# Top-2 routed expert feed-forward with LoRA over a top-k mask

A Trainium2 kernel in raw Bass, and a series of changes to it. Each change is traced through the code, then its result is given.

For each of four batches the kernel builds a 1024-row mask from `x`, stores it to DRAM, scores its rows and routes them into `T` = 23 tiles of 128 rows. Per tile, Pool gathers mask rows into `xg`, TensorE transposes them and runs `first_layer`, ScalarE applies Silu, and Vector's `gate` forms `g_full` and its fp16 parts in `g_parts`. TensorE then transposes those parts and runs `second_layer` into `pc`, ScalarE scales the result into one of two `y` slots, and Pool's `put_out` scatters it to DRAM. The engines run software-pipelined loops over the same tile index and fit the next batch's mask work between the tile steps. Counting semaphores such as `g_ready`, `gt_turned`, `gt_ready`, `y_done`, `y_ready` and `put` order every buffer's reuse across engines, and drains order dependent Vector steps.

## The inputs

The reference program's inputs, by name, type and shape:

~~~text
x: float32 [4, 1024, 1024]
fside_BxSx1_0: float32 [4, 1024, 1]
cond_2048: float32 [4, 1024]
L0_ffn_G: float32 [1024, 8]
L0_ffn_gate_w: float32 [8, 128, 1024]
L0_ffn_up_w: float32 [8, 128, 1024]
L0_ffn_down_w: float32 [8, 1024, 128]
L0_ffn_lora_A: float32 [8, 16, 1024]
L0_ffn_lora_B: float32 [8, 1024, 16]
~~~

## The kernel

This version passes the check below. Parts that the changes do not touch are left out, as marked.

~~~python
from contextlib import ExitStack
import concourse.bass as bass
from concourse import mybir
ALU = mybir.AluOpType
ACT = mybir.ActivationFunctionType
AX = mybir.AxisListType
F32 = mybir.dt.float32
F16 = mybir.dt.float16
BF16 = mybir.dt.bfloat16
I32 = mybir.dt.int32
U32 = mybir.dt.uint32
P = 128
QUAD = 32
K_TOP = 10240
DVE_COLS = 3072
GUESS = 7.17
SLOPE = 1.3 / 1.92
TINY_SQUARE = 2.0 ** -80
HALF_BIAS = float(127 * 2 ** 22 + 2 ** 22)
TWICE_BIAS = float(254 * 2 ** 23)
TO_WHOLE = 1.5 * 2.0 ** 23
RANGE = 2.0 ** 14
LIFT = 2.0 ** 4
LOWEST_BITS = -8388609
EXPONENT = 0x7F800000
SKIP = 4096.0
AIM = 28.0
BESIDE = 1.0 + 2.0 ** -21
def build(nc, x, side, cond, G, gate_w, up_w, down_w, lora_A, lora_B, out):
    B, S, H = x.shape
    E, F, _ = gate_w.shape
    R = lora_A.shape[1]
    C = S // P
    HT = H // P
    ROLES = 2
    Q = C * ROLES
    PARTS = 3
    VALS = 5
    NV = C * S
    ACT_COLS = NV - DVE_COLS
    COUNTS = 3
    DVE_CUTS = tuple(range(0, DVE_COLS + 1, S))
    ACT_CUTS = tuple(range(DVE_COLS, NV + 1, ACT_COLS // 4))
    DP, AP = len(DVE_CUTS) - 1, len(ACT_CUTS) - 1
    DVE_COUNTS = COUNTS * DP + 3
    ACT_COUNTS = COUNTS * AP
    SUMS = COUNTS + 3
    NEAR = 4
    BELOW_ORDER = (3, 0, 4, 1, 5, 2, 6, 7)
    OWN = DVE_COLS // S
    T = S * ROLES // P + E - 1
    N1 = 2 * F + R
    NG = F + R
    UP_AT, L_AT = F, 2 * F
    L_HI = F + R
    G_AT = L_HI + 2 * R
    NP = G_AT + F + R
    HALF = H // 2
    NX, NY = 3, 2
    PIECES, NC = 2 * C, 2
    assert F == P and E * R == P and E == 8 and C == 8 and B == 4
    SCALE_AT = {(0, 0): 0, (0, 1): 1, (0, 2): 2, (1, 0): 3, (1, 1): 4, (1, 2): 5, (2, 0): 6, (2, 1): 7}
    SIDE_SUM_AT = (1, 3)
    DIAG_AT = 3
    AIM_AT = {(2, 2): 1, (5, 1): 2, (8, 0): 3, (10, 1): 4}
    DVE_COUNT_AT = {(3, 1): (1, 0), (3, 2): (1, 1), (4, 0): (1, 2), (5, 2): (2, 0), (6, 0): (2, 1),
                    (6, 1): (2, 2), (8, 0): (3, 0), (8, 1): (3, 1), (8, 2): (3, 2)}
    ACT_COUNT_AT = {(3, 1): (1, 0), (3, 2): (1, 1), (3, 3): (1, 2), (4, 1): (1, 3), (5, 3): (2, 0),
                    (6, 1): (2, 1), (6, 2): (2, 2), (6, 3): (2, 3), (8, 2): (3, 0), (8, 3): (3, 1),
                    (9, 1): (3, 2), (9, 2): (3, 3)}
    SUM_AT = {(5, 0): 1, (7, 2): 2, (10, 0): 3}
    BELOW_AT = {10: (0, 2), 11: (4,), 12: (6, 7)}
    DVE_BELOW_AT = {(10, 1): 1, (11, 1): 3, (12, 1): 5}
    BEST_AT = {(10, 2): 0, (11, 0): 1, (11, 2): 2, (12, 0): 3, (12, 2): 4, (13, 0): 5, (13, 1): 6, (13, 2): 7}
    NEAREST_AT, NEAREST_SPREAD_AT = (14, 1), (14, 3)
    RANK_AT = {(15, 0): (0, 1), (15, 1): (2, 3)}
    PICK_AT, PICK_SUM_AT = (15, 2), (16, 0)
    MASK_AT = {(16, 1): (0, 1), (16, 2): (2, 3), (17, 0): (4, 5), (17, 1): (6, 7)}
    MASK_SUM_AT = (18, 1)
    CHECK_AT = (18, 2)
    TURN_AT = {(18, 3): 0, (19, 0): 1, (19, 3): 2, (20, 0): 3, (20, 3): 4, (21, 0): 5, (21, 3): 6, (22, 0): 7}
    STORE_MT_AT = {(18, 3): 0, (19, 0): 1, (19, 3): 2, (20, 0): 3, (20, 3): 4, (21, 0): 5, (21, 3): 6, (22, 0): 7}
    MAX_AT = {(19, 2): 0, (20, 0): 1, (20, 1): 2, (20, 2): 3, (21, 0): 4, (21, 2): 5, (22, 0): 6, (22, 2): 7}
    PIECE_AT = {**{j + 1: j for j in range(9)}, **{j + 4: j for j in range(9, PIECES)}}
    PIECES_FIRST = 14
    with ExitStack() as ctx:
        def sb(name, shape, dt):
            return ctx.enter_context(nc.sbuf_tensor(name, shape, dt))
        def ps(name, shape, dt=F32):
            return ctx.enter_context(nc.psum_tensor(name, shape, dt))
        def sem(name):
            return ctx.enter_context(nc.semaphore(name))
        w1 = sb("w1", [P, E, HT, 2, N1], F16)
        wd = sb("wd", [P, E, 2, H], F16)
        lb = sb("lb", [P, E, H], F16)
        v = sb("v", [P, C, S], F32)
        mask = sb("mask", [P, NV], F16)
        t_row = sb("t_row", [P, S], F32)
        xg = sb("xg", [P, NX, H], F16)
        xt = sb("xt", [P, 2, HT, P], F16)
        s_act = sb("s_act", [P, 2, NG], F32)
        g_full = sb("g_full", [P, 2, NG], F32)
        g_parts = sb("g_parts", [P, 2, NP], F16)
        gt = sb("gt", [P, 2, 3, P], F16)
        y = sb("y", [P, NY, H], F32)
        piece = sb("piece", [P, NC, 3, HALF], F32)
        gr_parts = sb("gr_parts", [P, HT, PARTS, E], BF16)
        ident = sb("ident", [P, P], F16)
        ones = sb("ones", [P, P], F32)
        minus_half = sb("minus_half", [P, P], F32)
        ones16 = sb("ones16", [P, P], F16)
        before = sb("before", [P, P], F16)
        slot_no = sb("slot_no", [P, P], F16)
        where = sb("where", [P, 2, 5, T], F32)
        small = sb("small", [P, 352], F32)
        v_flat = v[:, :, :].rearrange("p c s -> p (c s)")
        mt = t_row[:, :].bitcast(F16).rearrange("p (i t k) -> p i t k", i=2, t=HT)
        w1_raw = w1[:, :, :, :, :].rearrange("p e t q n -> p e (t q n)")
        raw_gate = [w1_raw[:, e, 0:2 * H].bitcast(F32) for e in range(E)]
        raw_up = [w1_raw[:, e, 2 * H:4 * H].bitcast(F32) for e in range(E)]
        raw_down = [wd[:, e, :, :].rearrange("p q h -> p (q h)").bitcast(F32) for e in range(E)]
        spare = piece[:, :, :, :].rearrange("p i k h -> p (i k h)")
        raw_A = spare[:, 0:H]
        flat_B = spare[:, H:2 * H]
        raw_B = flat_B.rearrange("p (e j r) -> p e j r", e=E, j=HT)
        ident32 = spare[:, 2 * H:2 * H + P]
        g_raw = spare[:, 2 * H + P:2 * H + P + HT * E].rearrange("p (a e) -> p a e", a=HT)
        g_rest = spare[:, 2 * H + 2 * P:2 * H + 2 * P + HT * E].rearrange("p (a e) -> p a e", a=HT)
        slot_int = spare[:, 2 * H + 3 * P:2 * H + 4 * P]
        unused = xt[:, 0, :, :].rearrange("p t k -> p (t k)").bitcast(BF16)
        parts_B = y[:, :, :].rearrange("p i h -> p (i h)").bitcast(F16)
        B_COLS = 3 * R
        parts_of_B = parts_B[:, 0:E * HT * B_COLS].rearrange("p (g n) -> p g n", n=B_COLS)
        norm_rows = g_full[:, :, :].rearrange("p i n -> p (i n)")[:, 0:2 * P].rearrange("p (k n) -> p k n", k=2)
        pairs_of = lambda c: mask[:, c * S:(c + 2) * S].bitcast(F32)
        places_below = (t_row[:, :], pairs_of(0), pairs_of(OWN))
        below = [places_below[i] for i in (0, 1, 0, 1, 2, 1, 0, 2)]
        diagonals = mask[:, 2 * S:3 * S].bitcast(F32).rearrange("p (j n) -> p j n", j=NEAR)
        unread = [mask[:, j * NEAR * P:(j + 1) * NEAR * P] for j in range(NEAR)]
        eq_slot = mask[:, 0:Q * P].rearrange("p (q k) -> p q k", q=Q)
        at = Q * P
        eq_tile = mask[:, at:at + Q * T].rearrange("p (q j) -> p q j", q=Q)
        at += Q * T
        table = mask[:, at:at + Q * T * VALS].rearrange("p (q j n) -> p q j n", q=Q, j=T)
        at += Q * T * VALS
        vals = mask[:, at:at + Q * VALS].rearrange("p (c r n) -> p c r n", c=C, r=ROLES)
        at += Q * VALS
        chosen = mask[:, at:at + Q * E].rearrange("p (c r e) -> p c r e", c=C, r=ROLES)
        at += Q * E
        both = mask[:, at:at + (C + 1) * E].rearrange("p (c e) -> p c e", c=C + 1)
        at += (C + 1) * E
        at += at % 2
        free = [at]
        def temp(n, dt=F32):
            free[0] += 2 * n
            assert free[0] <= NV
            return mask[:, free[0] - 2 * n:free[0]].bitcast(dt)
# ... lines 158 to 170 left out
        def cell(n=1):
            cells[0] += n
            assert cells[0] <= 352
            return small[:, cells[0] - n:cells[0]]
# ... lines 175 to 193 left out
        def table_of(n, i, dt=F32):
            return where[:, n % 2, i, :].bitcast(dt)
        mask_row = [table_of(n, 0, I32) for n in range(B)]
        put_row = [table_of(n, 1, I32) for n in range(B)]
        g_scale = [table_of(n, 2) for n in range(B)]
        y_scale = [table_of(n, 3) for n in range(B)]
        expert = [table_of(n, 4, I32) for n in range(B)]
# ... lines 201 to 205 left out
        whole = lambda b: b[:, :, :].rearrange("p a b -> p (a b)").rearrange("p (t k) -> p t k", t=HT)
        blocks = lambda b: b.bitcast(F16).rearrange("p (t k) -> p t k", t=HT)
        blocks_of = lambda b: b[:, :, :].rearrange("p a b -> p (a b)").bitcast(F16).rearrange(
            "p (e j k) -> p e j k", e=2, j=HT)
        l1 = [pa[:, i, 0:N1] for i in range(2)]
        xt_ps = blocks(pb[:, 0, :])
        gt_ps = blocks(pb[:, 1, :])[:, 0:3, :]
        mt_ps = blocks(pd[:, :])
        spread_ps = pd[:, 0:NEAR * P]
# ... lines 215 to 220 left out
        mask_rows = [nc.dram_tensor(f"mask_rows{i}", [S, H], F16, kind="Internal").ap() for i in range(2)]
        put_rows = [nc.dram_tensor(f"put_rows{i}", [ROLES * S, H], F32, kind="Internal").ap() for i in range(2)]
# ... lines 223 to 253 left out
        xt_turned, xt_ready, l1_done, silu_done = (
            sem(n) for n in ("xt_turned", "xt_ready", "l1_done", "silu_done"))
        g_ready, gt_turned, gt_ready, y_done, y_ready = (
            sem(n) for n in ("g_ready", "gt_turned", "gt_ready", "y_done", "y_ready"))
        x_rows = x.rearrange("b (p c) h -> b p c h", c=C)
        out_rows = out.rearrange("b (p c) h -> b p c h", c=C)
# ... lines 260 to 267 left out
        def tile(n, i):
            return T * n + i
        block = ctx.enter_context(nc.Block())
        @block.sync
        def _(sp):
            def load_x(n):
                for c in range(C):
                    sp.dma_start(v[:, c, :], x_rows[n][:, c, :]).then_inc(x_landed[c], 16)
            def load_side(n):
                sp.dma_start(side_t, side_rows[n]).then_inc(side_landed, 16)
            def load_t(n):
                sp.dma_start(t_row[:, :], cond[n].partition_broadcast(P)).then_inc(t_landed, 16)
# ... lines 280 to 294 left out
            def wait_put(n):
                for i in range(NY):
                    sp.wait_ge(put[i], 16 * len(range(i, T * (n + 1), NY)))
            def load_piece(n, j):
                u = PIECES * n + j
                at, c, half = u % NC, j // 2, j % 2
                cols = slice(half * HALF, (half + 1) * HALF)
                if u >= NC:
                    sp.wait_ge(piece_stored[at], 16 * (u // NC))
                sp.dma_start(piece[:, at, 0, :], x_rows[n][:, c, cols]).then_inc(piece_landed[at], 16)
                for r in range(ROLES):
                    sp.dma_start(piece[:, at, 1 + r, :],
                                 put_roles[n % 2][r][:, c, cols]).then_inc(piece_landed[at], 16)
            def store_piece(n, j):
                u = PIECES * n + j
                c, half = j // 2, j % 2
                sp.wait_ge(summed_piece, u + 1)
                sp.dma_start(out_rows[n][:, c, half * HALF:(half + 1) * HALF],
                             piece[:, u % NC, 0, :]).then_inc(piece_stored[u % NC], 16)
# ... lines 314 to 359 left out
        def _(pool):
            nc.gpsimd.memset(ones[:, :], 1.0)
            nc.gpsimd.memset(ones16[:, :], 1.0)
            nc.gpsimd.memset(ident[:, :], 0.0)
            nc.gpsimd.memset(ident32, 0.0)
            nc.gpsimd.memset(before[:, :], 1.0)
# ... lines 366 to 371 left out
            pool.drain()
            for eye in (ident[:, :], ident32):
                nc.gpsimd.affine_select(out=eye, in_=eye, compare_op=ALU.not_equal, fill=1.0, base=0,
                                        pattern=[[-1, P]], channel_multiplier=1)
# ... lines 376 to 389 left out
            def diagonal(n):
                pool.wait_ge(v_scaled, C * (n + 1))
                own = bass.AP(v, 0, [[C * S, P], [S + 1, C], [C, P]])
                nc.gpsimd.affine_select(out=own, in_=own, compare_op=ALU.not_equal, fill=lowest,
                                        base=0, pattern=[[0, C], [-1, P]],
                                        channel_multiplier=1).then_inc(diag_done, 1)
            def below_third(n, q):
                c = BELOW_ORDER[q]
                if q == 0:
                    pool.wait_ge(summed, SUMS * n + COUNTS + 1)
                elif q == 4:
                    pool.wait_ge(below_ready, (C - OWN) * n + 2)
                else:
                    pool.wait_ge(best_taken, C * n + {2: 1, 6: 3, 7: 5}[q])
                nc.gpsimd.tensor_tensor(below[q], v[:, c, :], mask[:, c * S:(c + 1) * S],
                                        ALU.mult).then_inc(below_ready, 1)
# ... lines 406 to 408 left out
            for k in range(PARTS):
                nc.gpsimd.tensor_copy(gr_parts[:, :, k, :], rest_of)
                pool.drain()
                if k < PARTS - 1:
                    nc.gpsimd.tensor_tensor(g_rest, rest_of, gr_parts[:, :, k, :], ALU.subtract)
                    pool.drain()
                    rest_of = g_rest
# ... lines 416 to 423 left out
            nc.gpsimd.tensor_tensor(parts_of_B[:, :, 2 * R:3 * R], flat_B.rearrange("p (g r) -> p g r", r=R),
                                    parts_of_B[:, :, 0:R], ALU.subtract)
            pool.drain()
            pool.sem_inc(b_cut, 1)
            def gather(n, i):
                g = tile(n, i)
                if g >= NX:
                    pool.wait_ge(xt_turned, g - NX + 1)
                pool.indirect_dma_start(
                    out=xg[:, g % NX, :], out_offset=None, in_=mask_rows[n % 2],
                    in_offset=bass.IndirectOffsetOnAxis(ap=mask_row[n][:, i:i + 1], axis=0),
                    bounds_check=S - 1, oob_is_err=False).then_inc(gathered[g % NX], 16)
            def put_out(n, i):
                g = tile(n, i)
                pool.wait_ge(y_ready, 2 * (g + 1))
                pool.indirect_dma_start(
                    out=put_rows[n % 2], out_offset=bass.IndirectOffsetOnAxis(ap=put_row[n][:, i:i + 1], axis=0),
                    in_=y[:, g % NY, :], in_offset=None,
                    bounds_check=ROLES * S - 1, oob_is_err=False).then_inc(put[g % NY], 16)
            def sum_piece(n, j):
                u = PIECES * n + j
                at = u % NC
                pool.wait_ge(piece_landed[at], 48 * (u // NC + 1))
                nc.gpsimd.tensor_tensor(piece[:, at, 0, :], piece[:, at, 0, :], piece[:, at, 1, :],
                                        ALU.add).then_inc(half_summed, 1)
                pool.wait_ge(half_summed, u + 1)
                nc.gpsimd.tensor_tensor(piece[:, at, 0, :], piece[:, at, 0, :], piece[:, at, 2, :],
                                        ALU.add).then_inc(summed_piece, 1)
            for n in range(B):
                pool.wait_ge(routed, n + 1)
                pool.wait_ge(mask_stored, 16 * (n + 1))
                for i in range(NX):
                    gather(n, i)
                if n >= 2:
                    pool.wait_ge(summed_piece, PIECES * (n - 1))
                for i in range(T):
                    if i == DIAG_AT and n + 1 < B:
                        diagonal(n + 1)
                    if i + NX < T:
                        gather(n, i + NX)
                    if i >= 3:
                        put_out(n, i - 3)
                    if n + 1 < B and i in BELOW_AT:
                        for q in BELOW_AT[i]:
                            below_third(n + 1, q)
                    if n > 0 and i in PIECE_AT:
                        sum_piece(n - 1, PIECE_AT[i])
                for i in range(T - 3, T):
                    put_out(n, i)
        @block.tensor
        def _(pe):
            pe.wait_ge(consts_ready, 1)
            def sum_one(n, k, at):
                pe.wait_ge(dve_counted, DVE_COUNTS * n + at)
                pe.matmul(total, ones[:, :], one_cnt, start=True, stop=True).then_inc(summed, 1)
            def sum_side(n):
                sum_one(n, 0, 1)
            def sum_count(n, k):
                pe.wait_ge(dve_counted, DVE_COUNTS * n + 1 + DP * k)
                pe.matmul(totals[:, 0:DP], ones[:, :], dve_cnt, start=True, stop=True)
                pe.wait_ge(act_counted, ACT_COUNTS * n + AP * k)
                pe.matmul(totals[:, DP:DP + AP], minus_half[:, :], act_cnt, start=True, stop=True).then_inc(summed, 1)
            def sum_pick(n):
                sum_one(n, COUNTS + 1, 1 + DP * COUNTS + 1)
            def sum_mask(n):
                sum_one(n, COUNTS + 2, 1 + DP * COUNTS + 2)
            def spread_nearest(n):
                pe.wait_ge(nearest_ready, n + 1)
                pe.matmul(spread_ps, ones[:, :], diagonals.rearrange("p j n -> p (j n)"),
                          start=True, stop=True).then_inc(nearest_spread, 1)
            def spread_norms():
                pe.wait_ge(norms_ready, 1)
                pe.matmul(pd[:, 0:2 * P], ones[:, :], norm_rows.rearrange("p k n -> p (k n)"),
                          start=True, stop=True).then_inc(norms_spread, 1)
            def turn_expert(e):
                pe.wait_ge(w_landed[e], 48)
                for i, (raw, bank) in enumerate(((raw_gate[e], pa), (raw_up[e], pb), (raw_down[e], pc))):
                    if e > 0:
                        pe.wait_ge(lo_cut, 3 * (e - 1) + i + 1)
                    for t in range(HT):
                        last = pe.transpose(whole(bank)[:, t, :], raw[:, t * P:(t + 1) * P], ident32)
                    last.then_inc(w_turned, 1)
            def turn_lora():
                pe.wait_ge(lo_cut, 3 * E - 2)
                pe.wait_ge(a_landed, 16)
                for t in range(HT):
                    last = pe.transpose(whole(pa)[:, t, :], raw_A[:, t * P:(t + 1) * P], ident32)
                last.then_inc(a_turned, 1)
                pe.wait_ge(b_cut, 1)
                for k in range(E // 2):
# ... lines 514 to 520 left out
                    for q in range(2 * HT):
                        at = (2 * HT * k + q) * B_COLS
                        last = pe.transpose(bank[:, q // HT, q % HT, :], parts_B[:, at:at + P], ident[:, :])
                    last.then_inc(b_turned, 1)
            def turn_mask(n, c):
                pe.wait_ge(mask_ready, n + 1)
                if n > 0 or c > 0:
                    pe.wait_ge(mt_ready, C * n + c)
                for t in range(HT):
                    last = pe.transpose(mt_ps[:, t, :], mask[:, c * S + t * P:c * S + (t + 1) * P],
                                        ident[:, :])
                last.then_inc(mask_turned, 1)
            def score(n, c):
                pe.wait_ge(mt_ready, C * n + c + 1)
                for t in range(HT):
                    last = pe.matmul(pm[:, c * PARTS * E:(c + 1) * PARTS * E], mt[:, c % 2, t, :],
                                     gr_parts[:, t, :, :].rearrange("p k e -> p (k e)"),
                                     start=(t == 0), stop=(t == HT - 1))
                if c == C - 1:
                    last.then_inc(scores_ready, 1)
            def rank(n):
                pe.wait_ge(chosen_ready, n + 1)
                flat = both.rearrange("p c e -> p (c e)")
                pe.matmul(ranks.rearrange("p c e -> p (c e)"), before[:, :], flat, start=True, stop=False)
                for c in range(C):
                    last = pe.matmul(ranks[:, c + 1:C + 1, :], ones16[:, :],
                                     both[:, c:c + 1, :].to_broadcast([P, C - c, E]),
                                     start=False, stop=(c == C - 1))
                last.then_inc(ranked, 1)
            def place_slots(n):
                pe.wait_ge(table_ready, n + 1)
                for q in range(Q):
                    last = pe.matmul(slots_ps.rearrange("p j n -> p (j n)"), eq_slot[:, q, :],
                                     table[:, q, :, :].rearrange("p j n -> p (j n)"),
                                     start=(q == 0), stop=(q == Q - 1))
                last.then_inc(slots_ready, 1)
            def turn_x(n, i):
                g = tile(n, i)
                pe.wait_ge(gathered[g % NX], 16 * (g // NX + 1))
                if g > 0:
                    pe.wait_ge(xt_ready, g)
                for t in range(HT):
                    last = pe.transpose(xt_ps[:, t, :], xg[:, g % NX, t * P:(t + 1) * P], ident[:, :])
                last.then_inc(xt_turned, 1)
            def load_expert(n, i):
                return pe.value_load(expert[n][0:1, i:i + 1], min_val=0, max_val=E - 1)
            def first_layer(n, i, e):
                g = tile(n, i)
                pe.wait_ge(xt_ready, g + 1)
                if g >= 2:
                    pe.wait_ge(g_ready, g - 1)
                for t in range(HT):
                    for k in range(2):
                        last = pe.matmul(l1[g % 2], xt[:, g % 2, t, :],
                                         w1[:, bass.ds(e, 1), t, k, :].rearrange("p o n -> p (o n)"),
                                         start=(t == 0 and k == 0), stop=(t == HT - 1 and k == 1))
                last.then_inc(l1_done, 1)
            def turn_g(n, i):
                g = tile(n, i)
                pe.wait_ge(g_ready, g + 1)
                if g > 0:
                    pe.wait_ge(gt_ready, g)
                for k, at in enumerate((G_AT, 0, F)):
                    last = pe.transpose(gt_ps[:, k, :], g_parts[:, g % 2, at:at + P], ident[:, :])
                last.then_inc(gt_turned, 1)
            def second_layer(n, i, e):
                g = tile(n, i)
                pe.wait_ge(gt_ready, g + 1)
                for half in range(2):
                    cols = slice(half * HALF, (half + 1) * HALF)
                    if g > 0:
                        pe.wait_ge(y_ready, 2 * (g - 1) + half + 1)
                    high, low, lora = (gt[:, g % 2, k, :] for k in range(3))
                    own = lambda w: w.rearrange("p o h -> p (o h)")
                    pe.matmul(pc[:, half, :], high, own(wd[:, bass.ds(e, 1), 0, cols]), start=True, stop=False)
                    pe.matmul(pc[:, half, :], high, own(wd[:, bass.ds(e, 1), 1, cols]), start=False, stop=False)
                    pe.matmul(pc[:, half, :], low, own(wd[:, bass.ds(e, 1), 0, cols]), start=False, stop=False)
                    pe.matmul(pc[:, half, :], lora, own(lb[:, bass.ds(e, 1), cols]),
                              start=False, stop=True).then_inc(y_done, 1)
            turn_expert(0)
            sum_side(0)
# ... lines 602 to 621 left out
            for n in range(B):
                pe.wait_ge(routed, n + 1)
                turn_x(n, 0)
                turn_x(n, 1)
                experts = {}
                more = n + 1 < B
                def between(i, spot):
                    if not more:
                        return
                    if (i, spot) == SIDE_SUM_AT:
                        sum_side(n + 1)
                    if (i, spot) in SUM_AT:
                        sum_count(n + 1, SUM_AT[i, spot])
                    if (i, spot) == NEAREST_SPREAD_AT:
                        spread_nearest(n + 1)
                    if (i, spot) == PICK_SUM_AT:
                        sum_pick(n + 1)
                    if (i, spot) == MASK_SUM_AT:
                        sum_mask(n + 1)
                    if (i, spot) in TURN_AT:
                        c = TURN_AT[i, spot]
                        turn_mask(n + 1, c)
                        if c > 0:
                            score(n + 1, c - 1)
                for i in range(T):
                    experts[i] = load_expert(n, i)
                    first_layer(n, i, experts[i])
                    between(i, 0)
                    if i + 2 < T:
                        turn_x(n, i + 2)
                    between(i, 1)
                    if i >= 1:
                        turn_g(n, i - 1)
                    between(i, 2)
                    if i >= 2:
                        second_layer(n, i - 2, experts[i - 2])
                    between(i, 3)
                if more:
                    score(n + 1, C - 1)
                turn_g(n, T - 1)
                second_layer(n, T - 2, experts[T - 2])
                if more:
                    rank(n + 1)
                second_layer(n, T - 1, experts[T - 1])
                if more:
                    place_slots(n + 1)
        @block.scalar
        def _(act):
            def exponential(n, c):
                act.wait_ge(max_ready, C * n + c + 1)
                nc.scalar.activation(v[:, c, :], v[:, c, :], ACT.Exp, bias=neg_max[:, c:c + 1],
                                     accum_out=row_sum[:, c:c + 1]).then_inc(exp_done, 1)
            def count(n, k, p):
                if p == 0:
                    if k == 1:
                        act.wait_ge(diag_done, n + 1)
                    act.wait_ge(threshold_ready, COUNTS * n + k)
# ... lines 679 to 681 left out
            def square(landed, amount, raw, k, done):
                act.wait_ge(landed, amount)
                if done:
                    act.wait_ge(squared, done)
                nc.scalar.activation(unused, raw, ACT.Square,
                                     accum_out=squares[:, k:k + 1]).then_inc(squared, 1)
# ... lines 688 to 701 left out
            def store_lora(k):
                act.wait_ge(b_turned, k + 1)
                nc.scalar.activation(
                    lb[0:B_COLS, 2 * k:2 * k + 2, :].rearrange("p e (j k) -> p e j k", j=HT),
                    lora_ps[(k + 1) % 3][0:B_COLS, :, :, :], ACT.Copy).then_inc(b_stored, 1)
            def store_mt(n, c):
                act.wait_ge(mask_turned, C * n + c + 1)
                nc.scalar.activation(mt[:, c % 2, :, :], mt_ps, ACT.Copy).then_inc(mt_ready, 1)
            def store_xt(n, i):
                g = tile(n, i)
                act.wait_ge(xt_turned, g + 1)
                if g >= 2:
                    act.wait_ge(l1_done, g - 1)
                nc.scalar.activation(xt[:, g % 2, :, :], xt_ps, ACT.Copy).then_inc(xt_ready, 1)
            def silu(n, i):
                g = tile(n, i)
                act.wait_ge(l1_done, g + 1)
                nc.scalar.activation(s_act[:, g % 2, 0:F], l1[g % 2][:, 0:F], ACT.Silu,
                                     scale=d1).then_inc(silu_done, 1)
            def store_y(n, i, half):
                g = tile(n, i)
                act.wait_ge(y_done, 2 * g + half + 1)
                if g >= NY and half == 0:
                    act.wait_ge(put[g % NY], 16 * (g // NY))
                nc.scalar.activation(y[:, g % NY, half * HALF:(half + 1) * HALF], pc[:, half, :], ACT.Copy,
                                     scale=y_scale[n][:, i:i + 1]).then_inc(y_ready, 1)
            def square_expert(e):
                square(w_landed[e], 48, raw_gate[e], 2 * e, 3 * e + 2)
                square(w_landed[e], 48, raw_up[e], 2 * e + 1, 3 * e + 3)
                square(w_landed[e], 48, raw_down[e], 2 * E + 1 + e, 3 * e + 4)
            def counts(n, k):
                for p in range(AP):
                    count(n, k, p)
# ... lines 735 to 755 left out
            def probabilities(n):
                act.wait_ge(logits_ready, n + 1)
                nc.scalar.activation(prob, logits, ACT.Exp).then_inc(probs_ready, 1)
# ... lines 759 to 763 left out
                exponential(1, c)
            for n in range(B):
                more = n + 1 < B
                def between(i, spot):
                    if more and (i, spot) in ACT_COUNT_AT:
                        k, p = ACT_COUNT_AT[i, spot]
                        count(n + 1, k, p)
                    if more and (i, spot) in STORE_MT_AT:
                        store_mt(n + 1, STORE_MT_AT[i, spot])
                store_xt(n, 0)
                store_xt(n, 1)
                for i in range(T):
                    silu(n, i)
                    between(i, 0)
                    if i + 2 < T:
                        store_xt(n, i + 2)
                    between(i, 1)
                    if i >= 2:
                        store_y(n, i - 2, 0)
                    between(i, 2)
                    if i >= 2:
                        store_y(n, i - 2, 1)
                    between(i, 3)
                store_y(n, T - 2, 0)
                store_y(n, T - 2, 1)
                if more:
                    probabilities(n + 1)
                store_y(n, T - 1, 0)
                store_y(n, T - 1, 1)
                if n + 2 < B:
                    for c in range(C):
                        exponential(n + 2, c)
        @block.vector
        def _(dve):
            V = nc.vector
            def maximum(n, c):
                dve.wait_ge(x_landed[c], 16 * (n + 1))
                V.tensor_reduce(neg_max[:, c:c + 1], v[:, c, :], AX.X, ALU.max,
                                negate=True).then_inc(max_ready, 1)
            def side_sum(n):
                dve.wait_ge(side_landed, 16 * (n + 1))
# ... lines 805 to 820 left out
            LACK = P * ACT_COLS / 2 - float(K_TOP)
            def aim(n, k):
# ... lines 823 to 841 left out
                elif k == 3:
                    V.tensor_scalar(miss_2, raw_miss, LACK, None, ALU.add)
                    V.tensor_scalar(miss_aim, raw_miss, LACK + AIM, None, ALU.add)
                    V.tensor_tensor(t_step, t_at[1], t_at[0], ALU.subtract)
                    dve.drain()
                    V.tensor_tensor(miss_step, miss_1, miss_2, ALU.subtract)
                    V.tensor_tensor(reach, t_step, miss_aim, ALU.mult)
                    dve.drain()
# ... lines 850 to 866 left out
            def below_third(n, q):
                c = BELOW_ORDER[q]
                if q == 1:
                    dve.wait_ge(summed, SUMS * n + COUNTS + 1)
                else:
                    dve.wait_ge(best_taken, C * n + q - 1)
                V.scalar_tensor_tensor(below[q], v[:, c, :], t_at[COUNTS - 1], v[:, c, :],
                                       ALU.is_lt, ALU.mult)
                dve.drain()
            def take_best(n, q):
                if BELOW_ORDER[q] >= OWN:
                    dve.wait_ge(below_ready, (C - OWN) * n + sum(c >= OWN for c in BELOW_ORDER[:q + 1]))
                V.max(best[:, 8 * q:8 * (q + 1)], below[q]).then_inc(best_taken, 1)
            def nearest_below(n):
                dve.drain()
                V.max(nearest, best)
                dve.drain()
                V.tensor_tensor(diagonals, ident[:, :].unsqueeze(1).to_broadcast([P, NEAR, P]),
                                nearest[:, 0:NEAR].unsqueeze(2).to_broadcast([P, NEAR, P]),
                                ALU.mult).then_inc(nearest_ready, 1)
# ... lines 887 to 925 left out
            def general_mask(n):
# ... lines 927 to 972 left out
                dve.drain()
                V.tensor_tensor(tab[:, 0:P], tab[:, P:2 * P], ident[:, :], ALU.mult)
                dve.drain()
                V.tensor_reduce(quota, tab[:, 0:P], AX.X, ALU.add)
                dve.drain()
                V.tensor_tensor(quota, eq_cnt, quota, ALU.subtract)
                dve.drain()
                V.tensor_tensor(quota, quota, gt_all, ALU.subtract)
                dve.drain()
                V.tensor_scalar(quota, quota, float(K_TOP), None, ALU.add)
# ... lines 983 to 1004 left out
            def cut_low(e):
                for i, (bank, high, low) in enumerate((
# ... lines 1007 to 1011 left out
                    V.scalar_tensor_tensor(low, whole(bank), s2 if i == 2 else s1, high, ALU.mult,
                                           ALU.subtract).then_inc(lo_cut, 1)
            def cut_lora_low():
                dve.wait_ge(a_high, 1)
                V.scalar_tensor_tensor(xt[:, 1, :, :], whole(pa), s1, xt[:, 0, :, :], ALU.mult,
                                       ALU.subtract).then_inc(a_low, 1)
                dve.drain()
                V.tensor_copy(w1[:, :, :, 1, L_AT:L_AT + R],
                              xt[:, 1, :, :].rearrange("p t (e r) -> p e t r", e=E)).then_inc(lora_ready, 1)
            def largest_norms():
# ... lines 1022 to 1024 left out
                dve.drain()
                V.tensor_tensor(norm_rows, ident[:, :].unsqueeze(1).to_broadcast([P, 2, P]),
                                norms.unsqueeze(2).to_broadcast([P, 2, P]), ALU.mult).then_inc(norms_ready, 1)
            def make_scales():
# ... lines 1029 to 1052 left out
            def choose(n):
# ... lines 1054 to 1063 left out
                V.tensor_tensor(logits, logits, top8[:, :, 0:1].to_broadcast([P, C, E]),
                                ALU.subtract).then_inc(logits_ready, 1)
                number = expert_no.unsqueeze(1).to_broadcast([P, C, E])
                for r in range(ROLES):
# ... lines 1068 to 1073 left out
            def weigh(n):
# ... lines 1075 to 1093 left out
                for k in range(PARTS):
                    V.tensor_copy(vals[:, :, :, 1 + k], pair)
                    if k < PARTS - 1:
                        dve.drain()
                        V.tensor_tensor(pair, pair, vals[:, :, :, 1 + k], ALU.subtract)
                        dve.drain()
                for r in range(ROLES):
# ... lines 1101 to 1145 left out
            def take_slots(n):
                dve.wait_ge(slots_ready, n + 1)
                pair = slots_ps[:, :, 0]
                V.tensor_scalar(none_here, pair, 0.0, SKIP, ALU.is_equal, ALU.mult)
                V.tensor_scalar(second_here, pair, float(S), -float(S), ALU.is_gt, ALU.mult)
                V.tensor_reduce(y_scale[n], slots_ps[:, :, 1:1 + PARTS], AX.X, ALU.add)
                V.tensor_scalar(g_scale[n], slots_ps[:, :, 4], one_scale, None, ALU.mult)
                dve.drain()
                V.tensor_scalar(y_scale[n], y_scale[n], y_unscale, None, ALU.mult)
                V.scalar_tensor_tensor(none_here, none_here, -1.0, pair, ALU.add, ALU.add)
                dve.drain()
                V.tensor_copy(put_row[n], none_here)
                V.tensor_tensor(mask_row[n], none_here, second_here, ALU.add)
                dve.drain()
                dve.sem_inc(routed, 1)
            def gate(n, i):
                g = tile(n, i)
                dve.wait_ge(silu_done, g + 1)
                if g >= 2:
                    dve.wait_ge(gt_turned, g - 1)
                V.scalar_tensor_tensor(g_full[:, g % 2, :], l1[g % 2][:, F:N1], g_scale[n][:, i:i + 1],
                                       s_act[:, g % 2, :], ALU.mult, ALU.mult)
                V.scalar_tensor_tensor(g_parts[:, g % 2, G_AT:NP], l1[g % 2][:, F:N1],
                                       g_scale[n][:, i:i + 1], s_act[:, g % 2, :], ALU.mult, ALU.mult)
                V.tensor_scalar(g_parts[:, g % 2, L_HI:G_AT].rearrange("p (k r) -> p k r", k=2),
                                l1[g % 2][:, L_AT:N1].unsqueeze(1).to_broadcast([P, 2, R]),
                                g_scale[n][:, i:i + 1], None, ALU.mult)
                dve.drain()
                V.tensor_tensor(g_parts[:, g % 2, 0:F + R], g_full[:, g % 2, :],
                                g_parts[:, g % 2, G_AT:NP], ALU.subtract).then_inc(g_ready, 1)
            def store_gt(n, i):
                g = tile(n, i)
                dve.wait_ge(gt_turned, g + 1)
                if g >= 2:
                    dve.wait_ge(y_done, 2 * (g - 1))
                V.tensor_copy(gt[:, g % 2, :, :], gt_ps).then_inc(gt_ready, 1)
            def route(n):
                choose(n)
                weigh(n)
                place_pairs(n)
                fill_table(n)
                take_slots(n)
            for c in range(C):
                maximum(0, c)
            side_sum(0)
            for c in range(C):
                scale_rows(0, c)
# ... lines 1193 to 1218 left out
            for n in range(B):
                more = n + 1 < B
                def between(i, spot):
                    here = (i, spot)
                    if not more:
                        return
                    if here == (0, 0):
                        side_sum(n + 1)
                    if here in SCALE_AT:
                        scale_rows(n + 1, SCALE_AT[here])
                    if here in AIM_AT:
                        aim(n + 1, AIM_AT[here])
                    if here in DVE_COUNT_AT:
                        k, p = DVE_COUNT_AT[here]
                        count(n + 1, k, p)
                    if here in DVE_BELOW_AT:
                        below_third(n + 1, DVE_BELOW_AT[here])
                    if here in BEST_AT:
                        take_best(n + 1, BEST_AT[here])
                    if here == NEAREST_AT:
                        nearest_below(n + 1)
                    if here in RANK_AT:
                        rank_nearest(n + 1, RANK_AT[here])
                    if here == PICK_AT:
                        pick(n + 1)
                    if here in MASK_AT:
                        make_mask(n + 1, MASK_AT[here])
                    if here == CHECK_AT:
                        check_mask(n + 1)
                    if n + 2 < B and here in MAX_AT:
                        maximum(n + 2, MAX_AT[here])
                for i in range(T):
                    between(i, 0)
                    gate(n, i)
                    between(i, 1)
                    if i >= 1:
                        store_gt(n, i - 1)
                    between(i, 2)
                store_gt(n, T - 1)
                if more:
                    route(n + 1)
            for c in range(C):
                dve.wait_ge(last_x_landed[c], 16)
                dve.wait_ge(rows_landed[c], 32)
                for r in range(ROLES):
                    last = V.tensor_tensor(v[:, c, :], v[:, c, :], last_put[c][r], ALU.add)
                    if r + 1 < ROLES:
                        dve.drain()
                last.then_inc(last_summed, 1)
_INS = ['x', 'fside_BxSx1_0', 'cond_2048', 'L0_ffn_G', 'L0_ffn_gate_w', 'L0_ffn_up_w',
        'L0_ffn_down_w', 'L0_ffn_lora_A', 'L0_ffn_lora_B']
_OUTS = [((4, 1024, 1024), 'float32')]
def kernel(**inputs):
    import numpy as _np
    import concourse.bacc as _bacc
    from concourse import mybir as _mybir
# ... lines 1275 to 1277 left out
    for name in _INS:
        a = _np.ascontiguousarray(inputs[name])
        arrays[f"in_{name}_dram"] = a
        args.append(nc.dram_tensor(f"in_{name}_dram", a.shape, _mybir.dt.from_np(a.dtype),
                                   kind="ExternalInput").ap())
    for i, (shape, dtype) in enumerate(_OUTS):
        dt = _mybir.dt.from_np(_np.dtype(dtype))
        args.append(nc.dram_tensor(f"out_{i}_dram", shape, dt, kind="ExternalOutput").ap())
# ... lines 1286 to 1289 left out
~~~

## The check

Each version is built for the chip and then run in the instruction-level simulator with its race detector on. The run must end, and the outputs must be finite and agree with the reference within bounds. A version can fail by a data race (a PSUM bank conflict among them), a semaphore race, a deadlock, NaN or inf, wrong values, a read of memory that it has not written, or a refusal by the build. The simulator fills memory that was never written with NaN and refuses most reads of bytes that still belong to an earlier tile.

## Change 1, to the kernel above

~~~diff
--- before.py
+++ after.py
@@ -56,6 +56,7 @@
     G_AT = L_HI + 2 * R
     NP = G_AT + F + R
     HALF = H // 2
+    NG_PARTS = 3
     NX, NY = 3, 2
     PIECES, NC = 2 * C, 2
     assert F == P and E * R == P and E == 8 and C == 8 and B == 4
@@ -99,8 +100,8 @@
         xg = sb("xg", [P, NX, H], F16)
         xt = sb("xt", [P, 2, HT, P], F16)
         s_act = sb("s_act", [P, 2, NG], F32)
-        g_full = sb("g_full", [P, 2, NG], F32)
-        g_parts = sb("g_parts", [P, 2, NP], F16)
+        g_full = sb("g_full", [P, NG], F32)
+        g_parts = sb("g_parts", [P, NG_PARTS, NP], F16)
         gt = sb("gt", [P, 2, 3, P], F16)
         y = sb("y", [P, NY, H], F32)
         piece = sb("piece", [P, NC, 3, HALF], F32)
@@ -131,7 +132,7 @@
         parts_B = y[:, :, :].rearrange("p i h -> p (i h)").bitcast(F16)
         B_COLS = 3 * R
         parts_of_B = parts_B[:, 0:E * HT * B_COLS].rearrange("p (g n) -> p g n", n=B_COLS)
-        norm_rows = g_full[:, :, :].rearrange("p i n -> p (i n)")[:, 0:2 * P].rearrange("p (k n) -> p k n", k=2)
+        norm_rows = g_parts[:, :, :].rearrange("p i n -> p (i n)").bitcast(F32)[:, 0:2 * P].rearrange("p (k n) -> p k n", k=2)
         pairs_of = lambda c: mask[:, c * S:(c + 2) * S].bitcast(F32)
         places_below = (t_row[:, :], pairs_of(0), pairs_of(OWN))
         below = [places_below[i] for i in (0, 1, 0, 1, 2, 1, 0, 2)]
@@ -461,14 +462,14 @@
                         diagonal(n + 1)
                     if i + NX < T:
                         gather(n, i + NX)
-                    if i >= 3:
-                        put_out(n, i - 3)
+                    if i >= 4:
+                        put_out(n, i - 4)
                     if n + 1 < B and i in BELOW_AT:
                         for q in BELOW_AT[i]:
                             below_third(n + 1, q)
                     if n > 0 and i in PIECE_AT:
                         sum_piece(n - 1, PIECE_AT[i])
-                for i in range(T - 3, T):
+                for i in range(T - 4, T):
                     put_out(n, i)
         @block.tensor
         def _(pe):
@@ -581,7 +582,7 @@
                 if g > 0:
                     pe.wait_ge(gt_ready, g)
                 for k, at in enumerate((G_AT, 0, F)):
-                    last = pe.transpose(gt_ps[:, k, :], g_parts[:, g % 2, at:at + P], ident[:, :])
+                    last = pe.transpose(gt_ps[:, k, :], g_parts[:, g % NG_PARTS, at:at + P], ident[:, :])
                 last.then_inc(gt_turned, 1)
             def second_layer(n, i, e):
                 g = tile(n, i)
@@ -650,14 +651,16 @@
                     if i + 2 < T:
                         turn_x(n, i + 2)
                     between(i, 1)
-                    if i >= 1:
-                        turn_g(n, i - 1)
+                    if i >= 2:
+                        turn_g(n, i - 2)
                     between(i, 2)
-                    if i >= 2:
-                        second_layer(n, i - 2, experts[i - 2])
+                    if i >= 3:
+                        second_layer(n, i - 3, experts[i - 3])
                     between(i, 3)
                 if more:
                     score(n + 1, C - 1)
+                turn_g(n, T - 2)
+                second_layer(n, T - 3, experts[T - 3])
                 turn_g(n, T - 1)
                 second_layer(n, T - 2, experts[T - 2])
                 if more:
@@ -778,12 +781,14 @@
                     if i + 2 < T:
                         store_xt(n, i + 2)
                     between(i, 1)
-                    if i >= 2:
-                        store_y(n, i - 2, 0)
+                    if i >= 3:
+                        store_y(n, i - 3, 0)
                     between(i, 2)
-                    if i >= 2:
-                        store_y(n, i - 2, 1)
+                    if i >= 3:
+                        store_y(n, i - 3, 1)
                     between(i, 3)
+                store_y(n, T - 3, 0)
+                store_y(n, T - 3, 1)
                 store_y(n, T - 2, 0)
                 store_y(n, T - 2, 1)
                 if more:
@@ -1161,18 +1166,18 @@
             def gate(n, i):
                 g = tile(n, i)
                 dve.wait_ge(silu_done, g + 1)
-                if g >= 2:
-                    dve.wait_ge(gt_turned, g - 1)
-                V.scalar_tensor_tensor(g_full[:, g % 2, :], l1[g % 2][:, F:N1], g_scale[n][:, i:i + 1],
+                if g >= NG_PARTS:
+                    dve.wait_ge(gt_turned, g - NG_PARTS + 1)
+                V.scalar_tensor_tensor(g_full[:, :], l1[g % 2][:, F:N1], g_scale[n][:, i:i + 1],
                                        s_act[:, g % 2, :], ALU.mult, ALU.mult)
-                V.scalar_tensor_tensor(g_parts[:, g % 2, G_AT:NP], l1[g % 2][:, F:N1],
+                V.scalar_tensor_tensor(g_parts[:, g % NG_PARTS, G_AT:NP], l1[g % 2][:, F:N1],
                                        g_scale[n][:, i:i + 1], s_act[:, g % 2, :], ALU.mult, ALU.mult)
-                V.tensor_scalar(g_parts[:, g % 2, L_HI:G_AT].rearrange("p (k r) -> p k r", k=2),
+                V.tensor_scalar(g_parts[:, g % NG_PARTS, L_HI:G_AT].rearrange("p (k r) -> p k r", k=2),
                                 l1[g % 2][:, L_AT:N1].unsqueeze(1).to_broadcast([P, 2, R]),
                                 g_scale[n][:, i:i + 1], None, ALU.mult)
                 dve.drain()
-                V.tensor_tensor(g_parts[:, g % 2, 0:F + R], g_full[:, g % 2, :],
-                                g_parts[:, g % 2, G_AT:NP], ALU.subtract).then_inc(g_ready, 1)
+                V.tensor_tensor(g_parts[:, g % NG_PARTS, 0:F + R], g_full[:, :],
+                                g_parts[:, g % NG_PARTS, G_AT:NP], ALU.subtract).then_inc(g_ready, 1)
             def store_gt(n, i):
                 g = tile(n, i)
                 dve.wait_ge(gt_turned, g + 1)
@@ -1251,9 +1256,10 @@
                     between(i, 0)
                     gate(n, i)
                     between(i, 1)
-                    if i >= 1:
-                        store_gt(n, i - 1)
+                    if i >= 2:
+                        store_gt(n, i - 2)
                     between(i, 2)
+                store_gt(n, T - 2)
                 store_gt(n, T - 1)
                 if more:
                     route(n + 1)
~~~

It runs `turn_g`, `second_layer`, `store_gt`, `store_y` and `put_out` one tile later, makes `g_parts` three deep and `g_full` single, and moves `norm_rows` into `g_parts`. Two things are to be checked: whether every cross-engine wait can still be met with the later calls and their tails, and whether `gate`'s write of `g_full` is ordered after the previous tile's subtract has read it.

At pass i TensorE needs `store_gt` of tile i-3 for both `turn_g(n, i - 2)` and `second_layer(n, i - 3, experts[i - 3])`, and `store_y` of i-4 for the latter. Vector and ScalarE issue these in pass i-1, from TensorE results of pass i-1 or earlier. `put_out(n, i - 4)` needs that same `store_y`. The tails run the tiles that are left, up to T-1, in order, so these waits can be met.

`g_full` is one buffer of 144 columns. `gate` reads it in its last instruction, the `ALU.subtract`, and the next `gate` writes it in its first. The `dve.drain()` stands before the subtract.

In batch 3 `between` does nothing. Tile 70's write follows tile 69's subtract directly. Its `silu_done` wait leads to `first_layer`, which waited for `g_ready` at 69: subtracts 0 to 68. `gt_turned` at 68 covers tiles 0 to 67. The Trainium skill's VectorE page lets an instruction that is not held start before earlier ones finish; with every operand at partition 0, this one is not held. The write races with the read. The first such pair is tiles 0 and 1 of batch 0: tile 1's `gate` has only its `silu_done` wait, the `first_layer` behind it waits for no `g_ready`, and only `scale_rows` calls, whose lines are left out, come between the two gates.

Verdict: it fails with a data race.

Result: the version failed with a data race.

~~~text
RaceCondition: Single-core race (core 0)
WRITE(g_full) without proper synchronization with prior op READ(g_full) which is DVE instruction #211, but this WRITE is only synchronized with DVE instructions through #210.
Prior Instruction I-21405 : DVE TensorTensor out=[dt.float16@g_parts_set:[[960, 128], [1, 144]]] in=[dt.float32@g_full_set:[[144, 128], [1, 144]], dt.float16@g_parts_set+176:[[960, 128], [1, 144]]] op=AluOpType.subtract  update:S[g_ready]++1
[cut]
~~~

## Change 2, to the kernel above

~~~diff
--- before.py
+++ after.py
@@ -56,6 +56,7 @@
     G_AT = L_HI + 2 * R
     NP = G_AT + F + R
     HALF = H // 2
+    NG_PARTS = 3
     NX, NY = 3, 2
     PIECES, NC = 2 * C, 2
     assert F == P and E * R == P and E == 8 and C == 8 and B == 4
@@ -99,8 +100,8 @@
         xg = sb("xg", [P, NX, H], F16)
         xt = sb("xt", [P, 2, HT, P], F16)
         s_act = sb("s_act", [P, 2, NG], F32)
-        g_full = sb("g_full", [P, 2, NG], F32)
-        g_parts = sb("g_parts", [P, 2, NP], F16)
+        g_full = sb("g_full", [P, NG], F32)
+        g_parts = sb("g_parts", [P, NG_PARTS, NP], F16)
         gt = sb("gt", [P, 2, 3, P], F16)
         y = sb("y", [P, NY, H], F32)
         piece = sb("piece", [P, NC, 3, HALF], F32)
@@ -131,7 +132,7 @@
         parts_B = y[:, :, :].rearrange("p i h -> p (i h)").bitcast(F16)
         B_COLS = 3 * R
         parts_of_B = parts_B[:, 0:E * HT * B_COLS].rearrange("p (g n) -> p g n", n=B_COLS)
-        norm_rows = g_full[:, :, :].rearrange("p i n -> p (i n)")[:, 0:2 * P].rearrange("p (k n) -> p k n", k=2)
+        norm_rows = g_parts[:, :, :].rearrange("p i n -> p (i n)").bitcast(F32)[:, 0:2 * P].rearrange("p (k n) -> p k n", k=2)
         pairs_of = lambda c: mask[:, c * S:(c + 2) * S].bitcast(F32)
         places_below = (t_row[:, :], pairs_of(0), pairs_of(OWN))
         below = [places_below[i] for i in (0, 1, 0, 1, 2, 1, 0, 2)]
@@ -461,14 +462,14 @@
                         diagonal(n + 1)
                     if i + NX < T:
                         gather(n, i + NX)
-                    if i >= 3:
-                        put_out(n, i - 3)
+                    if i >= 4:
+                        put_out(n, i - 4)
                     if n + 1 < B and i in BELOW_AT:
                         for q in BELOW_AT[i]:
                             below_third(n + 1, q)
                     if n > 0 and i in PIECE_AT:
                         sum_piece(n - 1, PIECE_AT[i])
-                for i in range(T - 3, T):
+                for i in range(T - 4, T):
                     put_out(n, i)
         @block.tensor
         def _(pe):
@@ -581,7 +582,7 @@
                 if g > 0:
                     pe.wait_ge(gt_ready, g)
                 for k, at in enumerate((G_AT, 0, F)):
-                    last = pe.transpose(gt_ps[:, k, :], g_parts[:, g % 2, at:at + P], ident[:, :])
+                    last = pe.transpose(gt_ps[:, k, :], g_parts[:, g % NG_PARTS, at:at + P], ident[:, :])
                 last.then_inc(gt_turned, 1)
             def second_layer(n, i, e):
                 g = tile(n, i)
@@ -778,12 +779,14 @@
                     if i + 2 < T:
                         store_xt(n, i + 2)
                     between(i, 1)
-                    if i >= 2:
-                        store_y(n, i - 2, 0)
+                    if i >= 3:
+                        store_y(n, i - 3, 0)
                     between(i, 2)
-                    if i >= 2:
-                        store_y(n, i - 2, 1)
+                    if i >= 3:
+                        store_y(n, i - 3, 1)
                     between(i, 3)
+                store_y(n, T - 3, 0)
+                store_y(n, T - 3, 1)
                 store_y(n, T - 2, 0)
                 store_y(n, T - 2, 1)
                 if more:
@@ -1160,19 +1163,21 @@
                 dve.sem_inc(routed, 1)
             def gate(n, i):
                 g = tile(n, i)
+                if g > 0:
+                    dve.wait_ge(g_ready, g)
                 dve.wait_ge(silu_done, g + 1)
-                if g >= 2:
-                    dve.wait_ge(gt_turned, g - 1)
-                V.scalar_tensor_tensor(g_full[:, g % 2, :], l1[g % 2][:, F:N1], g_scale[n][:, i:i + 1],
+                if g >= NG_PARTS:
+                    dve.wait_ge(gt_turned, g - NG_PARTS + 1)
+                V.scalar_tensor_tensor(g_full[:, :], l1[g % 2][:, F:N1], g_scale[n][:, i:i + 1],
                                        s_act[:, g % 2, :], ALU.mult, ALU.mult)
-                V.scalar_tensor_tensor(g_parts[:, g % 2, G_AT:NP], l1[g % 2][:, F:N1],
+                V.scalar_tensor_tensor(g_parts[:, g % NG_PARTS, G_AT:NP], l1[g % 2][:, F:N1],
                                        g_scale[n][:, i:i + 1], s_act[:, g % 2, :], ALU.mult, ALU.mult)
-                V.tensor_scalar(g_parts[:, g % 2, L_HI:G_AT].rearrange("p (k r) -> p k r", k=2),
+                V.tensor_scalar(g_parts[:, g % NG_PARTS, L_HI:G_AT].rearrange("p (k r) -> p k r", k=2),
                                 l1[g % 2][:, L_AT:N1].unsqueeze(1).to_broadcast([P, 2, R]),
                                 g_scale[n][:, i:i + 1], None, ALU.mult)
                 dve.drain()
-                V.tensor_tensor(g_parts[:, g % 2, 0:F + R], g_full[:, g % 2, :],
-                                g_parts[:, g % 2, G_AT:NP], ALU.subtract).then_inc(g_ready, 1)
+                V.tensor_tensor(g_parts[:, g % NG_PARTS, 0:F + R], g_full[:, :],
+                                g_parts[:, g % NG_PARTS, G_AT:NP], ALU.subtract).then_inc(g_ready, 1)
             def store_gt(n, i):
                 g = tile(n, i)
                 dve.wait_ge(gt_turned, g + 1)
@@ -1251,9 +1256,10 @@
                     between(i, 0)
                     gate(n, i)
                     between(i, 1)
-                    if i >= 1:
-                        store_gt(n, i - 1)
+                    if i >= 2:
+                        store_gt(n, i - 2)
                     between(i, 2)
+                store_gt(n, T - 2)
                 store_gt(n, T - 1)
                 if more:
                     route(n + 1)
~~~

It makes `g_full` single and `g_parts` three deep, adds a `g_ready` wait to `gate`, and delays `store_gt`, `store_y` and `put_out` by one tile. Two things are to be checked: whether the unmoved `turn_g` and `second_layer` can have their `gt_ready` and `y_ready` waits met without a cycle, and whether the waits in `gate` order each reuse of `g_full` and `g_parts`.

In the first batch, TensorE's pass i issues `first_layer` of i, `turn_x` of i+2, `turn_g(n, i - 1)`, then `second_layer` of i-2. The last two need `store_gt` of i-2, which Vector issues in pass i behind `gate` of i; that gate needs `silu` of i, fed by `first_layer` already issued. `store_gt` of i-2 needs `turn_g` of i-2 and `second_layer` of i-4, from passes i-1 and i-2.

The `y_ready` wait needs `store_y` of i-3, in ScalarE's pass i. Its `y_done` comes from TensorE's pass i-1, its `put` from `put_out` of i-5 in Pool's pass i-1. No link leads to a later TensorE call. Tails finish `store_gt` 21 and 22, `store_y` 20 to 22 and `put_out` 19 to 22.

In `gate`, `dve.wait_ge(g_ready, g)` means the subtracts of tiles 0 to g-1 are complete, so `g_full` has been read. `gt_turned` at g-2 means tiles 0 to g-3 are turned, and slot g%3 last held g-3. In each partition `norm_rows` takes 1,024 of the 1,920 bytes of `g_parts`.

Verdict: it passes the check.

Result: the version passed the check.

## Change 3, to the kernel above

~~~diff
--- before.py
+++ after.py
@@ -778,12 +778,14 @@
                     if i + 2 < T:
                         store_xt(n, i + 2)
                     between(i, 1)
-                    if i >= 2:
-                        store_y(n, i - 2, 0)
+                    if i >= 3:
+                        store_y(n, i - 3, 0)
                     between(i, 2)
-                    if i >= 2:
-                        store_y(n, i - 2, 1)
+                    if i >= 3:
+                        store_y(n, i - 3, 1)
                     between(i, 3)
+                store_y(n, T - 3, 0)
+                store_y(n, T - 3, 1)
                 store_y(n, T - 2, 0)
                 store_y(n, T - 2, 1)
                 if more:
~~~

It issues both halves of `store_y` one tile later in ScalarE's loop and adds the tile `T - 3` calls after it, leaving the other engines as they are. Two things are to be checked: whether the `y_ready` waits in `second_layer` and `put_out` can be met without a cycle through `put` and `y_done`, and whether `store_y` still covers every tile once and in order.

At pass i of the first batch, TensorE's `second_layer` of i-2 waits on `y_ready` for `store_y` of i-3, now in ScalarE's pass i. Ahead of it ScalarE runs `silu` of i and `store_xt` of i+2, whose inputs, `first_layer` and `turn_x`, TensorE issues before that `second_layer`. `store_y` of i-3 needs `y_done` from `second_layer` of i-3, one pass earlier, and `put` from `put_out` of i-5, in Pool's pass i-2.

That `put_out` needs `store_y` of i-5, in ScalarE's pass i-2. `put_out(n, i - 3)` in pass i needs `store_y` of i-3, whose chain was just followed. Pool's later gathers wait behind it, but `turn_x` of i+2 uses a gather from Pool's pass i-1. Every link goes back to an earlier call, so no circle forms.

With `T` = 23 the loop stores tiles 0 to 19 and the calls after it store 20, 21 and 22. Each tile gets half 0 then half 1, giving 46 increments of `y_ready` per batch in tile order. `second_layer` of 22 needs tile 21, stored before `probabilities`.

Verdict: it passes the check.

Result: the version passed the check.
